# A change to a kernel

A Trainium2 kernel in Tile. Each change is traced through the code before it is run; then its result is given, and at the end why.

## The inputs

From the reference program:

~~~python
kernel_name = 'mk_early_fusion_d2_tok_img256_23ad08'
~~~

The reference program's inputs, by name, type and shape:

~~~text
x: float32 [16, 1, 336, 336]
txt: float32 [16, 128, 256]
L0_tok_conv_w: float32 [4, 1, 2, 2]
L0_tok_conv_b: float32 [4]
L0_tok_wq: float32 [256, 256]
L0_tok_bq: float32 [256]
L0_tok_wk: float32 [256, 256]
L0_tok_bk: float32 [256]
L0_tok_wv: float32 [256, 256]
L0_tok_bv: float32 [256]
L0_tok_wo: float32 [256, 256]
L0_tok_bo: float32 [256]
L0_attn_w_qkv: float32 [768, 256]
L0_attn_b_qkv: float32 [768]
L0_attn_rel_pos: float32 [8, 127]
L0_attn_w_out: float32 [256, 256]
L0_attn_b_out: float32 [256]
L0_ffn_gate_w: float32 [256, 8]
L0_ffn_gate_b: float32 [8]
L0_ffn_W1: float32 [8, 256, 512]
L0_ffn_b1: float32 [8, 512]
L0_ffn_W2: float32 [8, 512, 256]
L0_ffn_b2: float32 [8, 256]
L1_attn_Wk1: float32 [256, 256]
L1_attn_bk1: float32 [256]
L1_attn_Wk2: float32 [256, 64]
L1_attn_bk2: float32 [64]
L1_attn_Wq1: float32 [256, 256]
L1_attn_bq1: float32 [256]
L1_attn_Wq2: float32 [256, 64]
L1_attn_bq2: float32 [64]
L1_attn_Wv: float32 [256, 256]
L1_attn_bv: float32 [256]
L1_attn_ln_w: float32 [256]
L1_attn_ln_b: float32 [256]
L1_attn_Wo: float32 [256, 256]
L1_attn_bo: float32 [256]
L1_ffn_W_ih: float32 [1024, 256]
L1_ffn_W_hh: float32 [1024, 256]
L1_ffn_b_ih: float32 [1024]
L1_ffn_b_hh: float32 [1024]
L1_ffn_W_lin: float32 [2, 256]
L1_ffn_b_lin: float32 [2]
L1_ffn_fw_att: float32 [1, 256]
L1_ffn_bw_att: float32 [1, 256]
~~~

## The kernel

This version passes the check below. Parts that the changes do not touch are left out, as marked.

~~~python
from contextlib import ExitStack
import numpy as np
import concourse.bass as bass
import concourse.tile as tile
from concourse import mybir
from concourse.masks import make_identity
from concourse._compat import with_exitstack
F32 = mybir.dt.float32
BF16 = mybir.dt.bfloat16
AF = mybir.ActivationFunctionType
ALU = mybir.AluOpType
AX = mybir.AxisListType
PSUM = bass.MemoryType.PSUM
D = 256
T = 569
NIMG = 441
NH = 8
E = 8
HID = 512
EPS = 1e-5
PI_BELOW = 3.1415925
ROUND = 12582912.0
NC = 9
COLS = NC * 128
_COL_WIDTHS = [
# ... lines 26 to 29 left out
COL = {}
# ... lines 31 to 34 left out
NCOL = _n
GROUPS = [[8, 0, 1, 2, 3, 4, 5, 6, 7]]
BLOCKS = [(0, 32)] + [(32 + 64 * i, 64) for i in range(8)] + [(544, 25)]
STEPS = 8
UNITS_OF = [[(u, min(STEPS, n - u)) for u in range(0, n, STEPS)] for _, n in BLOCKS]
RUNS = []
for _j, (_, _n) in enumerate(BLOCKS):
# ... lines 42 to 45 left out
TILE = 256
REGION = [8 * 128 * len(g) + TILE for g in GROUPS]
WHOLE = [(2 * 8 * 128 * len(g) - E * TILE // 2 + TILE - 1) // TILE for g in GROUPS]
TILES = [
    w + (2 * 8 * 128 * len(g) + E * (TILE // 2 - 1)) // (TILE // 2) - 2 * w for w, g in zip(WHOLE, GROUPS)
]
WPACK = 2 * HID + 4 + 4 * D + D
ROW = {n: i * D for i, n in enumerate(["bo", "b_out"])}
NROW = 2 * D
WIDE = D + 2
KEPT = 1 + 8 * NC * 128
EDGES = [110, 220, 330]
SPANS = [(0, 110), (111, 220), (221, 330), (331, 441)]
FLOW = {n: i * D for i, n in enumerate(["l1_bv", "l1_bo"])}
# ... lines 60 to 63 left out
NFLOW = FLOW["region"] + len(GROUPS) * E
def time_of_rows():
    seq = np.zeros(COLS, np.int64)
    tok = np.zeros(COLS, np.int64)
    for c in range(8):
        seq[c * 128 : (c + 1) * 128] = np.arange(128) // 64
        tok[c * 128 : (c + 1) * 128] = 32 + 64 * c + np.arange(128) % 64
    for s in range(2):
        at = 1024 + 64 * s
        seq[at : at + 64] = s
        tok[at : at + 64] = np.concatenate([544 + np.arange(25), np.full(7, -1), np.arange(32)])
    return seq, tok
UNITS = np.arange(D).reshape(4, 2, 32).transpose(1, 0, 2).reshape(-1)
ENGINES = {
    mybir.EngineType.PE, mybir.EngineType.DVE, mybir.EngineType.Activation, mybir.EngineType.Pool
}
COLUMN = 0.00169
TURN = 0.11
HOP = 0.06
OVERLAP = {"PE": 0.0, "DVE": 0.08, "ACT": 0.1, "POOL": 0.03}
DRAIN = 0.17
TO_TILES = {None: 0.0, "all": 0.0, "32": 0.11, "64": 0.15}
FROM_TILES = {None: 0.0, "all": 0.0, "32": 0.18, "64": 0.19}
SAME_TILES = 0.3
AHEAD = 1.0
STEP = {
# ... lines 90 to 103 left out
}
def uses(engine):
    return [engine[:-1], "+"] if engine[-1] == "+" else [engine]
class Stream:
    def __init__(self, steps, chain=False):
        self.steps, self.chain = steps, chain
        self.head, self.ready, self.over, self.rank = None, 0.0, False, 0
class Order:
    def __init__(self, usual=None):
        self.usual = usual
        self.free = dict.fromkeys(("PE", "DVE", "ACT", "POOL", "+"), 0.0)
        self.events, self.ends = {}, dict.fromkeys(STEP, 0.0)
        self.now, self.table, self.tiles, self.chosen = 0.0, None, None, None
        self.spare = 0.1
        self.forks, self.held, self.freed = [], set(), {}
    def mark(self, event, after=0.0):
        self.events[event] = self.now + after
    def fork(self, steps):
        s = Stream(steps)
        s.ready, s.rank = self.now + HOP, self.current.rank
        self.forks.append(s)
    def unlock(self, name):
        self.held.discard(name)
        self.freed[name] = self.now
    def past(self, event):
        return self.events.get(event, self.now + 1) <= self.now
    def advance(self, s):
        self.now, self.current = s.ready, s
        s.head = next(s.steps, None)
        s.over = s.head is None
        self.settle(s)
    def settle(self, s):
        while s.head is not None and s.head[0] in ("at", "lock", "pause", "rank"):
# ... lines 137 to 150 left out
    def blocked(self, s):
        return s.over or s.head[0] in ("at", "lock")
    def limits(self, s):
        free, ends, first = dict(self.free), dict(self.ends), {}
        names = list(STEP)
        at = names.index(s.head)
# ... lines 157 to 174 left out
        while self.forks or not all(s.over for s in (until or streams)):
# ... lines 176 to 198 left out
                    other = kind != self.tiles if engine == "PE" else kind not in (None, self.table)
                    if other:
                        us += 1.3 if engine != "PE" else FROM_TILES[self.tiles] + TO_TILES[kind]
# ... lines 202 to 232 left out
def kernel_body(ctx: ExitStack, tc: tile.TileContext, a: dict, out: bass.AP):
    nc = tc.nc
    NB = out.shape[0]
    NP = NB // 2
    const = ctx.enter_context(tc.tile_pool(name="const", bufs=1))
    ident = const.tile([128, 128], F32, name="ident")
    make_identity(nc, ident)
    cols = const.tile([128, NCOL], F32, name="cols")
    nc.sync.dma_start(cols, a["cols"])
    flow = const.tile([128, NFLOW], F32, name="flow")
    nc.scalar.dma_start(flow, a["flow"].to_broadcast([128, NFLOW]))
    mhalf = const.tile([128, NC], F32, name="mhalf")
    nc.vector.memset(mhalf, -0.5)
    def col(name, i=0, lo=0, hi=128):
        return cols[lo:hi, COL[name] + i : COL[name] + i + 1]
    def row(name, n=D, lo=0, hi=128):
        return rows[lo:hi, ROW[name] : ROW[name] + n]
    def frow(name, n=D, at=0):
        return flow[:, FLOW[name] + at : FLOW[name] + at + n]
    first_part = ExitStack()
    hp = first_part.enter_context(tc.tile_pool(name="hp", bufs=1))
    ps = first_part.enter_context(tc.tile_pool(name="first_ps", bufs=1, space=PSUM))
    rows = hp.tile([128, NROW], F32, name="rows")
    nc.scalar.dma_start(rows, a["rows"].to_broadcast([128, NROW]))
    def load_kxn(pool, name, k, n, eng=None):
        t = pool.tile([128, k, n], F32, name=name)
        (eng or nc.sync).dma_start(t, a[name].rearrange("(k p) n -> p k n", p=128))
        return t
    def place_of(name, slot):
        return ps.tile([128, 512], F32, name=name, tag=f"first{slot}", bufs=1)
    taps = {}
    def load_taps(b):
        taps[b] = hp.tile([128, 4, 2, NIMG], F32, name=f"taps{b}", tag="taps", bufs=2)
        nc.sync.dma_start(taps[b], a["taps"][b].rearrange("p (i k t) -> p i k t", i=4, k=2))
    NG = len(GROUPS)
    dram = ctx.enter_context(tc.tile_pool(name="dram", bufs=1, space=bass.MemoryType.DRAM))
    HD = [dram.tile([128, NC, D], F32, name=f"HD{p}") for p in range(NP)]
    XS = [dram.tile([E * r + TILE, WIDE], F32, name=f"XS{g}") for g, r in enumerate(REGION)]
    YT = dram.tile([3 * KEPT + max(TILES) * TILE, D], F32, name="YT")
    route = tc.alloc_tile_pool(name="route", bufs=1, side="right")
    tiling = tc.alloc_tile_pool(name="tiling", bufs=1, side="right")
    share = route.tile([128, NP, 2, NC], F32, name="share")
    slot = route.tile([128, NP, 2, NC], F32, name="slot")
    place0 = route.tile([128, 1, E], F32, name="place0")
    before = route.tile([128, E, E], F32, name="before")
    strict = route.tile([128, 128], F32, name="strict")
    ones = route.tile([128, 128], F32, name="ones")
    between = route.tile([128, 1], F32, name="between")
    zeros = route.tile([128, TILE // 128, WIDE], F32, name="zeros")
    gw = route.tile([128, 2, E], F32, name="gw")
    def fill(g, ins):
        tc.declare_no_dep(ins.ins, group=f"fill{g}", reason="rows apart")
        tc.add_to_no_dep_group(f"fill{g}", ins.ins)
    def keep(ins):
        tc.declare_no_dep(ins.ins, group="kept rows", reason="rows apart")
        tc.add_to_no_dep_group("kept rows", ins.ins)
    first = Order()
    H, XN, LG, made = {}, {}, {}, []
    CHUNKS = [7, 0, 1, 2, 3, 4, 5, 6, 8]
    PARTS = [(p, 0, NC) for p in range(NP - 1)] + [(NP - 1, lo, hi) for lo, hi in ((0, 4), (4, 7), (7, NC))]
    WINDOWS = 4
    ROWS, XNS = 18, 4
    xns = {}
    def unit(n):
        p, i = divmod(n, NC)
        return (p, CHUNKS[i]) if p < NP - 1 else (p, i)
    def rows_of(p, c):
        while len(made) >= ROWS:
            before = ("normed", *made[len(made) - ROWS])
            if before in first.events:
                break
            yield "at", before
        made.append((p, c))
        H[p, c] = hp.tile([128, D + E + 1], F32, name=f"h{p}_{c}", tag="h", bufs=ROWS)
        return H[p, c]
# ... lines 308 to 322 left out
    def setup():
        load_taps(0)
        edges = tmp.tile([128, 4, NB, 6], F32, name="edges")
        nc.scalar.dma_start(edges, a["edges"].rearrange("p (i b x) -> p i b x", i=4, b=NB))
        ew = tmp.tile([128, 5, 6], F32, name="ew")
        nc.scalar.dma_start(ew, a["edge_w"].rearrange("p (i x) -> p i x", i=5))
        wq = load_kxn(tmp, "tok_wq", 2, D)
        wk = load_kxn(tmp, "tok_wk", 2, D)
# ... lines 331 to 337 left out
        wmask = tmp.tile([128, 64], F32, name="wmask")
# ... lines 339 to 358 left out
        part = tmp.tile([128, NB, 6], F32, name="edge_part")
# ... lines 360 to 394 left out
        for m in range(2):
            mm = place_of(f"wout_t{m}", 5)
            woutT = tmp.tile([128, 2, 128], F32, name=f"woutT{m}")
# ... lines 398 to 407 left out
        for name in ("bv", "vb", "ob"):
            every[name] = tmp.tile([128, 2, 128], F32, name=f"{name}_every")
# ... lines 410 to 423 left out
        nc.vector.tensor_copy(win_b[:, D:], mm[:, D : D + E])
    def wait_for_units(p, kind="token", units=range(7)):
        for c in units:
            yield "at", (kind, p, c)
    def features():
        for b in range(NB):
            if b > 3:
                yield from wait_for_units(b // 2 - 2)
            fT = fTs[b] = wk.tile([128, 2, NIMG], F32, name=f"fT{b}", tag="fT", bufs=4)
            src = taps.pop(b)
# ... lines 434 to 451 left out
    def projections():
        for b in range(NB):
            p, s = divmod(b, 2)
            yield "at", ("features", b)
            if p:
                yield from wait_for_units(p - 1)
            fT = fTs[b]
            for m in range(2):
# ... lines 460 to 474 left out
            V = TV[s] = wk.tile([128, 4, D], F32, name=f"tV{b}", tag=f"tV{s}", bufs=1)
# ... lines 476 to 494 left out
    def tokens(slot):
        last = NIMG - 384
        for n in range(slot, 7 * NP, 2):
# ... lines 498 to 501 left out
            for m in range(2):
                yield "PE", 0.76, "64"
# ... lines 504 to 508 left out
            top = wk.tile([128, 1], F32, name=f"ttop{n}", tag=f"ttop{slot}", bufs=1)
            yield "DVE", 0.61
            nc.vector.tensor_reduce(top, sc[:, :NIMG], AX.X, ALU.max, negate=True)
            P = wk.tile([128, NIMG], F32, name=f"tP{n}", tag=f"tP{slot}", bufs=1)
            share_ = wk.tile([128, 1], F32, name=f"tsum{n}", tag=f"tsum{slot}", bufs=1)
# ... lines 514 to 522 left out
            PT = wk.tile([128, 4, 128], F32, name=f"tPT{n}", tag=f"tPT{slot}", bufs=1)
            yield "ACT", 0.5
            nc.scalar.copy(PT[:, :3, :], pt[:, :3, :])
            yield "ACT", 0.28
            nc.scalar.copy(PT[:last, 3, :], pt[:last, 3, :])
            mm = place_of(f"tav{n}", 4 + slot)[:, :D]
            for t in range(4):
                m = min(128, NIMG - 128 * t)
                yield "PE", 0.44, "64"
# ... lines 532 to 543 left out
            for q, i in to:
# ... lines 545 to 547 left out
                )
            first.mark(("token", p, c))
    def norm(h, to, name, slot):
        st = wk.tile([128, 6], F32, name=f"{name}_st", tag=f"st{slot}", bufs=1)
        yield "DVE", 0.43
        nc.vector.bn_stats(st, h[:, :D])
        mv = wk.tile([128, 2], F32, name=f"{name}_mv", tag=f"mv{slot}", bufs=1)
        yield "DVE", 0.18
        nc.vector.bn_aggr(mv, st)
        rstd = wk.tile([128, 1], F32, name=f"{name}_rstd", tag=f"rstd{slot}", bufs=1)
        yield "POOL", 0.85 if name[0] == "r" else 1.28
        over = mv[:, 1:2]
        nc.gpsimd.tensor_scalar(over, over, EPS, None, ALU.add)
        nc.gpsimd.tensor_tensor(rstd, over, mhalf[:, :1], ALU.pow)
        if name[0] == "w":
            nc.gpsimd.tensor_tensor(h[:, D + E :], over, half, ALU.pow)
        yield "DVE+", 0.5
        nc.vector.tensor_scalar(to, h[:, :D], mv[:, 0:1], rstd, ALU.subtract, ALU.mult)
        return rstd
    def norms():
        for n in range(NC * NP):
            p, c = unit(n)
            if n >= XNS:
                yield "at", ("turned", *unit(n - XNS))
            yield "at", ("token", p, min(c, 6)) if c != 7 else ("text", p)
            xn = xns[p, c] = wk.tile([128, D], F32, name=f"wxn{p}_{c}", tag="wxn", bufs=XNS)
            yield from norm(H[p, c], xn, f"w{p}_{c}", "w")
            first.mark(("columns", p, c))
    def sent_rows(p, c, h, slot):
        if p not in XN:
            if p > 1:
                yield "at", ("sent", p - 2)
            if p not in XN:
                LG[p] = wk.tile([128, NC, E], F32, name=f"LG{p}", tag="LG", bufs=2)
                XN[p] = xnp.tile([128, NC, WIDE], F32, name=f"XN{p}", tag="XN", bufs=2)
                yield "POOL", 0.2
                nc.gpsimd.tensor_copy(XN[p][:, :, D], cols[:, COL["row"] + NC * p : COL["row"] + NC * (p + 1)])
        rstd = yield from norm(h, XN[p][:, c, :D], f"r{p}_{c}", slot)
        yield "DVE", 0.19
        nc.vector.scalar_tensor_tensor(
            LG[p][:, c, :], h[:, D : D + E], rstd, frow("gate_b", E), ALU.mult, ALU.add
        )
        first.mark(("normed", p, c))
    def half_of_keys(u, kb, qk, rows, engine):
        for r in rows:
            own = slice(32 * r, 32 * r + 32)
            yield engine, 0.4
            (nc.scalar.copy if engine == "ACT" else nc.vector.tensor_copy)(
                kb[own, :, :, r, :], qk[own, 1].rearrange("p m (w x) -> p m w x", w=2)
            )
        first.mark(("keys", u, engine))
    def windows(slot):
        kb, vb = KB[slot], VB[slot]
        for n in range(slot, NC * NP, WINDOWS):
# ... lines 602 to 609 left out
            xT = wk.tile([128, 2, 128], F32, name=f"wxT{u}", tag=f"wxT{slot}", bufs=1)
# ... lines 611 to 614 left out
            for m in range(2):
                for j in range(2):
                    for k in range(2):
                        yield "PE", 0.25
# ... lines 619 to 622 left out
            q = wk.tile([128, 2, 128], F32, name=f"wq{u}", tag=f"wq{slot}", bufs=1)
# ... lines 624 to 640 left out
            S = wk.tile([128, NH, 64], F32, name=f"wS{u}", tag=f"wS{slot}", bufs=1)
# ... lines 642 to 656 left out
            for k in range(2):
                yield "PE", 0.06, "64"
# ... lines 659 to 663 left out
            top = wk.tile([128, NH], F32, name=f"wtop{u}", tag=f"wtop{slot}", bufs=1)
            yield "DVE", 0.68
            nc.vector.tensor_reduce(top, S, AX.X, ALU.max)
            yield "DVE", 0.2
# ... lines 668 to 670 left out
            for odd in range(2):
                own = slice(64 * odd, 64 * odd + 64)
                yield "ACT", 0.4
                nc.scalar.copy(
                    vb[own, :, :, odd, :], v[own].rearrange("p w (g d) -> p w g d", g=4)
                )
            yield "POOL+", 1.06
            nc.gpsimd.tensor_tensor(S, S, top.unsqueeze(2).to_broadcast([128, NH, 64]), ALU.subtract)
            yield "ACT", 0.63
            nc.scalar.activation(S, S, AF.Exp)
            rs = wk.tile([128, NH], F32, name=f"wrs{u}", tag=f"wrs{slot}", bufs=1)
# ... lines 682 to 693 left out
            PT = wk.tile([128, 4, 128], F32, name=f"wPT{u}", tag=f"wPT{slot}", bufs=1)
# ... lines 695 to 707 left out
            AT = wk.tile([128, 2, 128], F32, name=f"wAT{u}", tag=f"wAT{slot}", bufs=1)
# ... lines 709 to 720 left out
    def routing():
        for p, lo, hi in PARTS:
# ... lines 723 to 726 left out
            red = wk.tile([128, n], F32, name=f"red{u}", tag="red", bufs=1)
# ... lines 728 to 739 left out
            gt = wk.tile([128, n, E, E], F32, name=f"gt{u}", tag="gt", bufs=1)
            eq = wk.tile([128, n, E, E], F32, name=f"eq{u}", tag="eq", bufs=1)
# ... lines 742 to 751 left out
            rank = wk.tile([128, n, E], F32, name=f"rank{u}", tag="rank", bufs=1)
            yield "DVE", 0.75
            nc.vector.tensor_reduce(rank, gt, AX.X, ALU.add)
            picked = wk.tile([128, 2, n, E], F32, name=f"picked{u}", tag="picked", bufs=1)
            one, two = picked[:, 0], picked[:, 1]
            both = wk.tile([128, n, E], F32, name=f"both{u}", tag="both", bufs=1)
# ... lines 758 to 761 left out
            ahead = wk.tile([128, n + 1, E], F32, name=f"ahead{u}", tag="ahead", bufs=1)
# ... lines 763 to 774 left out
            place = wk.tile([128, n, E], F32, name=f"place{u}", tag="place", bufs=1)
# ... lines 776 to 781 left out
            part = wk.tile([128, 2, n, E], F32, name=f"part{u}", tag="part", bufs=1)
# ... lines 783 to 796 left out
            at = wk.tile([128, 2, n], mybir.dt.int32, name=f"at{u}", tag="at", bufs=3)
# ... lines 798 to 800 left out
    def send(p, lo, hi, at):
        for c in range(lo, hi):
            for i in range(2):
                yield "POOL", 1.27
                fill(0, nc.gpsimd.indirect_dma_start(
                    out=XS[0],
                    out_offset=bass.IndirectOffsetOnAxis(ap=at[:, i, c - lo : c - lo + 1], axis=0),
                    in_=XN[p][:, c, :], in_offset=None,
                ))
                nc.gpsimd.memset(between, 0.0)
        if hi == NC:
            first.mark(("sent", p))
    with tc.manual_schedule(engines=ENGINES):
        wqkv = hp.tile([128, 2, 3 * D], F32, name="wqkv")
        wout = hp.tile([128, 2, D + E], F32, name="wout")
        rel = hp.tile([128, NH, 64], F32, name="rel")
        relm = hp.tile([128, NH, 64], F32, name="relm")
        QK = hp.tile([128, 2, D], F32, name="QK")
        VO = hp.tile([128, 2, D], F32, name="VO")
        qb = hp.tile([128, 2], F32, name="qb")
        tok_b = hp.tile([128, D], F32, name="tok_b")
        win_b = hp.tile([128, D + E], F32, name="win_b")
        half = hp.tile([128, 1], F32, name="half")
        mixed = hp.tile([128, NB, 2, len(EDGES)], F32, name="mixed")
        QT = [hp.tile([128, 2, 448], F32, name=f"tQ{s}") for s in range(2)]
        KB = [hp.tile([128, 2, 2, 4, 64], F32, name=f"KB{i}") for i in range(WINDOWS)]
        VB = [hp.tile([128, 2, 4, 2, 32], F32, name=f"VB{i}") for i in range(WINDOWS)]
        fTs, TV = {}, [None, None]
        with tc.tile_pool(name="tok_w", bufs=1) as tmp:
            setup()
        wk = first_part.enter_context(tc.tile_pool(name="first", bufs=1))
        xnp = tc.alloc_tile_pool(name="sent", bufs=1, side="right")
# ... lines 833 to 838 left out
    HB = [dram.tile([128, D], F32, name=f"HB{p}") for p in range(NP)]
    HF = [dram.tile([NB, n, D], F32, name=f"HF{j}") for j, (_, n) in enumerate(BLOCKS)]
    XCD = [dram.tile([8, NB, n, 96], F32, name=f"XCD{j}") for j, (_, n) in enumerate(BLOCKS)]
    XO_AT = [NB * (BLOCKS[0][1] + 4 * at) * 64 for at, _ in BLOCKS]
    XOD = dram.tile([XO_AT[-1] + 4 * NB * BLOCKS[-1][1] * 64], F32, name="XOD")
    def own_part(block):
        n = BLOCKS[block][1]
        v = XOD[XO_AT[block] : XO_AT[block] + 4 * NB * n * 64]
        return v.rearrange("(q b t x) -> q b t x", q=4, b=NB, x=64)
    def own_and_ahead(j, u, n):
        row = BLOCKS[j][1] * 64
        v = XOD[XO_AT[j] - NB * row + 64 * u :]
        return bass.AP(v.tensor, v.offset, [[NB * row, 4], [row, 2 * NB], [1, n * 64]])
    PHD = dram.tile([128, 2, NP * 128], F32, name="PHD")
    VD = dram.tile([128, NP, D], F32, name="VD")
    PD = dram.tile([128, sum(map(len, UNITS_OF)), D], F32, name="PD")
    ls = ctx.enter_context(tc.tile_pool(name="lstm", bufs=1))
    ps = ctx.enter_context(tc.tile_pool(name="flow_ps", bufs=1, space=PSUM))
    Whh = ls.tile([128, 2, 4 * D], F32, name="W_hh")
    wl = ls.tile([128, 2, 128], F32, name="wl")
    lin = ls.tile([128, 2, 2], F32, name="lin")
    shut = ls.tile([128, 1], F32, name="shut")
    weights = ls.tile([128, 3, 2], F32, name="weights")
    begins = {n: ls.tile([128, NB * (n + 1)], F32, name=f"begins{n}") for n in {n for _, _, n in RUNS}}
    XC = [ls.tile([128, STEPS, 96], F32, name=f"xc{i}") for i in range(2)]
    XO = [ls.tile([128, STEPS, 64], F32, name=f"xo{i}") for i in range(2)]
    nil = ls.tile([128, 96], BF16, name="nil")
    GC = ps.tile([128, 512], F32, name="gates")
    GO = ps.tile([128, 512], F32, name="out_gate")
    XS_OF = [ls.tile([128, 2, 2 * STEPS, 2 * NB], F32, name=f"X{i}") for i in range(4)]
    one3 = ls.tile([128, 128], BF16, name="one3")
    lstm_b = ls.tile([128, 4 * D], F32, name="lstm_b")
    bias3 = {n: ls.tile([128, 2, D], BF16, name=f"{n}3") for n in ("l1_bv", "l1_bo")}
    bg = ExitStack()
    l1w = bg.enter_context(tc.tile_pool(name="l1w", bufs=1))
    Wih = l1w.tile([128, 2, 4 * D], F32, name="W_ih")
    l1 = {n: l1w.tile([128, 2, D], F32, name=n) for n in ("Wk1", "Wq1", "Wv", "Wo")}
    l1["W2"] = l1w.tile([128, 2, 2, 64], F32, name="W2")
    masks = l1w.tile([128, 2, 128], F32, name="masks")
    none = l1w.tile([128, 1], F32, name="none")
    S = [l1w.tile([128, 2, 2, D], F32, name=f"S{p}") for p in range(0, NP, 2)]
    def cell_columns(w):
        return w.rearrange("p (i r) -> p i r", i=2)[:, :, :384].rearrange("p i (a x) -> p i a x", a=4)
    def out_columns(w):
        return w.rearrange("p (i r) -> p i r", i=2)[:, :, 384:]
    def prepare(mo):
        yield "at", ("tile", 0, 1)
        def kxn(n):
            return a[n].rearrange("(k p) n -> p k n", p=128)
        lb = S[0].rearrange("p i k d -> p (i k d)")
        nc.sync.dma_start(lin, kxn("W_lin"))
        for t, of in ((lstm_b, 0), (lb, 1)):
# ... lines 891 to 898 left out
        yield "at", ("tile", 0, 12)
# ... lines 900 to 910 left out
        for i, of, by in ((0, weights[:, 0, :], 0.5), (1, by_unit[1], -0.5), (2, by_unit[1], 0.5)):
# ... lines 912 to 934 left out
        for n, t in bias3.items():
# ... lines 936 to 938 left out
            pieces = mo.tile([1, 3, D], BF16, name=n + "_pieces", tag="pieces", bufs=1)
# ... lines 940 to 955 left out
    def product(out, lhsT, rhs, start, stop):
        for m in range(0, out.shape[0], 32):
            own = slice(m, min(m + 32, out.shape[0]))
            nc.tensor.matmul(out[own], lhsT[:, own], rhs, start=start, stop=stop)
    def bank(name, slot):
        return ps.tile([128, 512], F32, name=name, tag=f"bank{slot}", bufs=1)
    plan = Order(usual="32")
    def experts(g, mo, slots):
        NT, whole, most = TILES[g], WHOLE[g], E * REGION[g]
        bounded = "counts are bounded by the number of rows"
        behind = tiling.tile([128, E], mybir.dt.int32, name=f"behind{g}", tag="behind", bufs=1)
        nc.vector.tensor_copy(behind, place0[:, g, :])
        _, at = nc.values_load_multi_w_load_instructions(
            behind[0:1, :], engines=[mybir.EngineType.Activation], min_val=0, max_val=most - TILE,
            skip_runtime_bounds_check_because=bounded,
        )
        between_ = tiling.tile([128, E], F32, name=f"between{g}", tag="between", bufs=1)
# ... lines 973 to 977 left out
        count = tiling.tile([128, E], F32, name=f"count{g}", tag="count", bufs=1)
# ... lines 979 to 981 left out
        warm = tiling.tile([128, 1], F32, name=f"warm{g}", tag="warm", bufs=1)
        nc.scalar.activation(warm, count[:, :1], AF.Gelu)
        plan.table = "gelu"
        half = TILE // 2
        halves = tiling.tile([128, E], F32, name=f"halves{g}", tag="halves", bufs=1)
        need = tiling.tile([128, E], F32, name=f"need{g}", tag="need", bufs=1)
        for to, x, by, off in (
            (halves, count, 1.0 / half, 0.5 - 0.5 / half), (need, halves, 0.5, -0.25)
        ):
# ... lines 991 to 993 left out
        end = tiling.tile([128, E + 1], F32, name=f"end{g}", tag="end", bufs=1)
        nc.vector.memset(end[:, 0:1], 0.0)
        nc.vector.tensor_tensor_scan(end[:, 1:], ones[:, :E], need, 0.0, ALU.mult, ALU.add)
        past = tiling.tile([128, NT, E], F32, name=f"past{g}", tag="past", bufs=1)
        expert = tiling.tile([128, NT], F32, name=f"expert{g}", tag="expert", bufs=1)
        first = tiling.tile([128, NT], F32, name=f"first{g}", tag="first", bufs=1)
        where = tiling.tile([128, 2, NT], mybir.dt.int32, name=f"where{g}", tag="where", bufs=1)
# ... lines 1001 to 1021 left out
        used = tiling.tile([128, E + 1], F32, name=f"used{g}", tag="used", bufs=1)
        begin = tiling.tile([128, E + 1], F32, name=f"begin{g}", tag="begin", bufs=1)
        left = tiling.tile([128, E], F32, name=f"left{g}", tag="left", bufs=1)
# ... lines 1025 to 1047 left out
        spare = tiling.tile([128, 2, NT], F32, name=f"spare{g}", tag="spare", bufs=1)
# ... lines 1049 to 1052 left out
        def planned(i, lo, hi, top):
            return nc.values_load_multi_w_load_instructions(
                where[0:1, i, lo:hi], engines=[mybir.EngineType.SP], min_val=0, max_val=top,
                skip_runtime_bounds_check_because=bounded,
            )[1]
        loaded, bufs = [], slots + 1
        def rows_in(j):
            return 2 if j < whole else 1
# ... lines 1061 to 1064 left out
        def weights(j, e=None):
            e = planned(1, j, j + 1, E - 1)[0] if e is None else e
            w = mo.tile([128, WPACK], F32, name=f"w{g}_{j}", tag="w", bufs=bufs)
            nc.sync.dma_start(w, a["wpack"][bass.ds(e, 1)].rearrange("e p n -> (e p) n"))
            return w
        def load(n, w=None):
            j = order[n]
            at = planned(0, j, j + 1, most)[0]
            xs = mo.tile([128, 2, WIDE], F32, name=f"xs{g}_{j}", tag="xs", bufs=bufs)
            n = rows_in(j)
            nc.sync.dma_start(
                xs[:, :n, :], XS[g][bass.ds(at, 128 * n), :].rearrange("(i p) d -> p i d", p=128)
            )
            loaded.append((xs, weights(j) if w is None else w))
# ... lines 1079 to 1081 left out
        def back_to_rows(j, ys, to):
            for i in range(rows_in(j)):
                yield "POOL", 1.27
                keep(nc.gpsimd.indirect_dma_start(
                    out=YT, out_offset=bass.IndirectOffsetOnAxis(ap=to[:, i : i + 1], axis=0),
                    in_=ys[:, i, :], in_offset=None,
                ))
                nc.gpsimd.memset(between, 0.0)
        def tiles(slot):
            for at, j in list(enumerate(order))[slot::slots]:
# ... lines 1092 to 1116 left out
                xT = mo.tile([128, 2, TILE], F32, name=f"xt{g}_{j}", tag=f"xt{slot}", bufs=1)
                xT = xT[:, :, : 128 * n]
                nc.vector.tensor_copy(xT, tr[:, :, : 128 * n])
                second = mo.tile([128, 2], F32, name=f"second{g}_{j}", tag=f"second{slot}", bufs=1)
# ... lines 1121 to 1125 left out
                to = mo.tile([128, 2], mybir.dt.int32, name=f"to{g}_{j}", tag=f"rows{slot}", bufs=2)
                yield "DVE", 0.2
                nc.vector.tensor_tensor(second[:, :n], second[:, :n], xs[:, :n, D], ALU.add)
                apart = mo.tile([128, 2], F32, name=f"apart{g}_{j}", tag=f"apart{slot}", bufs=1)
# ... lines 1130 to 1135 left out
                hT = mo.tile([128, 4, TILE], F32, name=f"hT{g}_{j}", tag=f"hT{slot}", bufs=1)
# ... lines 1137 to 1161 left out
                ys = mo.tile([128, 2, D], F32, name=f"ys{g}_{j}", tag=f"ys{slot}", bufs=2)
# ... lines 1163 to 1168 left out
    def copy(to, src, scale=None, bias=None):
        if plan.chosen == "DVE":
            if scale is None:
                nc.vector.tensor_copy(to, src)
            else:
                nc.vector.tensor_scalar(to, src, scale, bias, ALU.mult, ALU.add)
        elif scale is None:
            nc.scalar.copy(to, src)
        else:
            nc.scalar.activation(to, src, AF.Identity, scale=scale, bias=bias)
    last_kept, last_state = {}, {}
    def stats(src, name, slot, scale=None):
        n = src.shape[1]
        mv = wk.tile([128, 2, 2], F32, name=name + "_mv", tag=f"mv{slot}", bufs=1)
        st = wk.tile([128, 2, 6], F32, name=name + "_st", tag=f"st{slot}", bufs=1)
# ... lines 1184 to 1189 left out
        rstd = wk.tile([128, 2], F32, name=name + "_rstd", tag=f"rstd{slot}", bufs=1)
# ... lines 1191 to 1200 left out
    def norm(src, mv, rstd, name, slot):
        xn = wk.tile([128, 2, D], F32, name=name, tag=f"xn{slot}")
        if name[0] == "r":
            less = wk.tile([128, 2], F32, name=name + "_less", tag=f"less{slot}", bufs=1)
            yield "DVE", 0.17
            nc.vector.scalar_tensor_tensor(
                less, mv[:, :, 0], -1.0, rstd, ALU.mult, ALU.mult
            )
            for c in range(src.shape[1]):
                yield "DVE/ACT", 0.54, 0.46
                copy(xn[:, c, :], src[:, c, :], rstd[:, c : c + 1], less[:, c : c + 1])
            return xn
        for c in range(src.shape[1]):
            yield "DVE+", 0.42
            nc.vector.tensor_scalar(
                xn[:, c, :], src[:, c, :], mv[:, c, 0:1], rstd[:, c : c + 1],
                ALU.subtract, ALU.mult,
            )
        return xn
    def turn(xn, name, slot, n=2):
        tr = bank(name, slot)[:, : 256 * n].rearrange("p (k n) -> p k n", k=2)
        for c in range(n):
            for k in range(2):
                yield "PE", TURN, "all"
                nc.tensor.transpose(
                    tr[:, k, c * 128 : (c + 1) * 128], xn[:, c, k * 128 : (k + 1) * 128], ident
                )
        return tr
    def front(p, c, n, at, slot):
        u = f"{p}_{c}"
        both = slice(at, at + 2)
        if slot in last_kept:
            yield "at", last_kept[slot]
        last_kept[slot] = ("kept", p, c)
        h = wk.tile([128, 2, D], F32, name=f"fh{u}", tag=f"fh{slot}")
# ... lines 1236 to 1238 left out
        for j in range(2):
            y = wk.tile([128, 2, D], F32, name=f"yg{u}_{j}", tag=f"yg{slot}_{j}")
# ... lines 1241 to 1254 left out
        mv, rstd = yield from stats(h, f"f{u}", slot)
        xn = yield from norm(h, mv, rstd, f"fxn{u}", slot)
        tr = yield from turn(xn, f"ftr{u}", slot)
        xT = wk.tile([128, 2, 256], F32, name=f"fxT{u}", tag=f"xT{slot}")
# ... lines 1259 to 1261 left out
        for name in ("k", "q"):
            e = bank(f"e{name}{u}", slot).rearrange("p (k n) -> p k n", k=2)
            g[name] = wk.tile([128, 2, 256], F32, name=f"g{name}{u}", tag=f"g{name}{slot}")
# ... lines 1265 to 1294 left out
        y = wk.tile([128, 2, 256], F32, name=f"fy{u}", tag=f"xn{slot}")
# ... lines 1296 to 1317 left out
    def kept(p, c, at, slot, hb, h, mv, rstd):
        more = wk.tile([128, 2, 2], F32, name=f"more{p}_{c}", tag=f"more{slot}")
# ... lines 1320 to 1334 left out
    def add_to_state(p, c, u, slot, S2, kT, V, at):
        for s in range(2):
            if c == 8:
                own = wk.tile([128, 2, D], F32, name=f"own{u}_{s}", tag=f"own{slot}")
# ... lines 1339 to 1356 left out
    def back(p, c, batch, at, slot, late=False):
# ... lines 1358 to 1372 left out
        w = wk.tile([128, 2, 128], F32, name=f"w{u}", tag=f"w{slot}")
# ... lines 1374 to 1395 left out
        if c8:
            h = wk.tile([128, n, D], F32, name=f"bh{u}", tag=f"bh{slot}")
# ... lines 1398 to 1419 left out
        mv, rstd = yield from stats(r, f"r{u}", slot, col("isq", c))
        xn = yield from norm(r, mv, rstd, f"rxn{u}", slot)
        tr = yield from turn(xn, f"rtr{u}", slot)
        nT = wk.tile([128, 2, 128 * n], F32, name=f"nT{u}", tag=f"nT{slot}")
# ... lines 1424 to 1442 left out
        else:
            h = wk.tile([128, n, D], F32, name=f"bh{u}", tag=f"bh{slot}")
# ... lines 1445 to 1455 left out
        mv, rstd = yield from stats(h, f"d{u}", slot)
        xn = yield from norm(h, mv, rstd, f"dxn{u}", slot)
        tr = yield from turn(xn, f"dtr{u}", slot, n)
        xT = wk.tile([128, 2, 128 * n], F32, name=f"dxT{u}", tag=f"xT{slot}")
        yield "DVE/ACT", 0.35 * n, 0.3 * n
        copy(xT, tr)
        for i in range(2 * n):
# ... lines 1463 to 1472 left out
            xp = wk.tile([128, 512], F32, name=f"xp{u}_{i}", tag=f"xp{slot}", bufs=2)
# ... lines 1474 to 1488 left out
    BATCHES = [(c, p0, late) for c, late in [(8, False)] + [(c, False) for c in range(8)] + [(8, True)]
               for p0 in (0, 4)]
    batches = {}
    def batch_of(n):
        if n not in batches:
            batches[n] = (
                wk.tile([128, 2, 512], F32, name=f"PHI{n}", tag="PHI", bufs=2),
                wk.tile([128, 4, D], F32, name=f"V{n}", tag="V", bufs=2),
                wk.tile([128, 4, D], F32, name=f"hb{n}", tag="hb", bufs=2),
            )
        return batches[n]
    def fronts(slot):
        for n, (c, p0, late) in enumerate(BATCHES):
# ... lines 1502 to 1518 left out
    def backs(slot):
        for n, (c, p0, late) in enumerate(BATCHES):
            if late:
                for other in range(2):
                    yield "at", ("back", n - 2, other)
                if n not in batches:
                    PHI, V, _ = batch_of(n)
# ... lines 1526 to 1533 left out
    UNITS_ALL = [(j, u, n) for j, units in enumerate(UNITS_OF) for u, n in units]
    hidden = {}
    tail = {"stored": 0, "at": 0}
    run_of = {(j, u): r for r, (j, u, _) in enumerate(RUNS)}
    sums = {}
    def steps():
        act = ls.tile([128, 4 * 32], F32, name="act_init", tag="act", bufs=3)
        nc.vector.memset(act[:, 96:], 0.0)
        before, begun, loaded, read = None, {}, set(), {}
        def load(k):
            j, u, n = UNITS_ALL[k]
            loaded.add(k)
            nc.sync.dma_start(
                XC[k % 2][:, :n, :], XCD[j][:, :, u : u + n, :].rearrange("a b t x -> (a b) t x")
            )
            nc.sync.dma_start(
                XO[k % 2][:, :n, :].rearrange("p t x -> p (t x)"), own_and_ahead(j, u, n)
            )
            plan.mark(("loaded", k), 4.0)
        def clear(g, n, last):
            for q in range(4):
                nc.tensor.matmul(
                    g[32 * q : 32 * q + 32, :n], nil[:, :32], nil[:, :n], start=True, stop=last
                )
        def begin(k, t):
            yield "input"
            begun[k, t] = nc.scalar.copy(GC[:, :96], XC[k % 2][:, t, :])
            ordered_by_products(begun[k, t], read.pop(0, None))
        def begin_out(k, t):
            yield "out input"
            begun[k, t, 1] = nc.scalar.copy(GO[:, :64], XO[k % 2][:, t, :])
            ordered_by_products(begun[k, t, 1], read.pop(1, None))
        def ordered_by_products(ins, other):
            if other is not None and before is not None:
                tc.declare_no_dep(
                    ins.ins, other.ins, reason="a product between them waits for the first"
                )
            return ins
        def ready(k):
            n = 2 * UNITS_ALL[k][0]
            return [("back", n + i, slot) for i in range(2) for slot in range(2)]
        for k, (j, u, n) in enumerate(UNITS_ALL):
# ... lines 1576 to 1589 left out
            X = hidden[r][:, :, u - RUNS[r][1] :, :]
            for t in range(n):
# ... lines 1592 to 1630 left out
                to = ls.tile([128, 64], F32, name=f"to{at}", tag="to", bufs=3)
# ... lines 1632 to 1638 left out
                ab = ls.tile([128, 2, 32], F32, name=f"ab{at}", tag="ab", bufs=2)
# ... lines 1640 to 1644 left out
                act = ls.tile([128, 4 * 32], F32, name=f"act{at}", tag="act", bufs=3)
# ... lines 1646 to 1649 left out
                cT = ls.tile([128, 2 * NB], F32, name=f"cT{at}", tag="cT", bufs=2)
# ... lines 1651 to 1657 left out
                th = ls.tile([128, 2, NB], F32, name=f"th{at}", tag="th", bufs=2)
# ... lines 1659 to 1662 left out
                toT = ls.tile([128, 2, 2 * NB], F32, name=f"toT{at}", tag="toT", bufs=2)
# ... lines 1664 to 1675 left out
    def sums_of(r, j, u, n, X):
        m, units = NB * min(n, STEPS), -(-n // STEPS)
        hf = ls.tile([128, 2, D], F32, name=f"hf{r}", tag="hf", bufs=3)
        nc.sync.dma_start(hf[:m, :units, :].rearrange("p i d -> p (i d)"), by_rows(HF[j], u, n))
        logit = ps.tile([128, 512], F32, name=f"fin{r}", tag="fin", bufs=1)
# ... lines 1681 to 1687 left out
        w = ls.tile([128, 2, NB, n + 1], F32, name=f"w{r}", tag="w2", bufs=1)
        yield "ACT", 0.2
        if r:
            m_, before = sums[r - 1]
            nc.scalar.copy(w[:, :, :, 0], before[:, :, :, m_])
        else:
            nc.scalar.activation(w[:, :, :, 0], X[:, :, 0, :], AF.Identity, scale=0.0)
# ... lines 1695 to 1700 left out
        before = ls.tile([128, 2, NB, n + 1], F32, name=f"sum{r}", tag="sum", bufs=2)
        sums[r] = n, before
        for k in range(2):
            yield "DVE+", 0.1 + 0.0025 * NB * (n + 1)
            nc.vector.tensor_tensor_scan(
                before[:, k].rearrange("p b t -> p (b t)"), begins[n],
                w[:, k].rearrange("p b t -> p (b t)"), 0.0, ALU.mult, ALU.add,
            )
        y = ls.tile([128, 2, NB, n], F32, name=f"y{r}", tag="y", bufs=1)
        for k in range(2):
            yield "DVE+", 0.14 + 0.0022 * NB * n
            nc.vector.scalar_tensor_tensor(
                y[:, k], before[:, k, :, :n], weights[:, 0, k : k + 1],
                X[:, k].rearrange("p t b -> p b t"), ALU.mult, ALU.add,
            )
# ... lines 1716 to 1719 left out
        turned = ps.tile([128, 512], F32, name=f"turned{r}", tag="fin", bufs=1)
        turned = turned.rearrange("p (i k x) -> p i k x", i=2, k=2)
        for i in range(units):
            for k in range(2):
                yield "PE", TURN, "all"
                nc.tensor.transpose(
                    turned[:m, i, k, :],
                    y[:, k].rearrange("p b (t i) -> p i (b t)", i=units)[:, i, :], ident,
                )
        yield "DVE", 0.69 if units > 1 else 0.42
        o = hf[:, :units, :]
        if "O" in tail:
            o = tail["O"][:, tail["at"] : tail["at"] + units, :]
        for i in range(units):
            nc.vector.tensor_tensor(
                by_q(o[:m, i, :]), turned[:m, i].rearrange("p k (q x) -> p q k x", q=4),
                by_q(hf[:m, i, :]), ALU.add,
            )
        if "O" not in tail:
            nc.sync.dma_start(PD[:, tail["at"] : tail["at"] + units, :], o)
            tail["stored"] += units
        tail["at"] += units
    def by_rows(v, u, n):
        v = v[:, u : u + n, :]
        return v if n <= STEPS else v.rearrange("b (t i) d -> b t (i d)", i=n // STEPS)
    def by_q(v):
        return v.rearrange("p (q k x) -> p q k x", q=4, k=2)
    def all_sums():
        for r, (j, u, n) in enumerate(RUNS):
            yield "at", ("steps", r)
            yield from sums_of(r, j, u, n, hidden.pop(r)[:, :, :, NB:])
            plan.mark(("sums", r))
    with tc.manual_schedule(engines=ENGINES):
        mo = tc.alloc_tile_pool(name="moe", bufs=1)
# ... lines 1754 to 1757 left out
        wk = bg.enter_context(tc.tile_pool(name="pha", bufs=1))
        for i in (2, 3):
            keys_of[i] = [
                wk.tile([128, 2, 128], F32, name=f"kT{i}_{s}", tag=f"kT{i}_{s}") for s in range(2)
# ... lines 1762 to 1766 left out
        op = ctx.enter_context(tc.tile_pool(name="out", bufs=1))
        tail["O"] = op.tile([128, sum(map(len, UNITS_OF)), D], F32, name="O")
# ... lines 1769 to 1773 left out
    all_rows = op.tile([128, 2, NB, STEPS], F32, name="all_rows")
# ... lines 1775 to 1779 left out
    last = ps.tile([128, 512], F32, name="last", tag="fin", bufs=1)
    last = last.rearrange("p (i k x) -> p i k x", i=2, k=2)
# ... lines 1782 to 1785 left out
    T1 = op.tile([128, D], F32, name="T1")
    nc.vector.tensor_copy(by_q(T1), last[:, 0].rearrange("p k (q x) -> p q k x", q=4))
    O, at, done = tail["O"], 0, 0
    for r, (j, u, n) in enumerate(RUNS):
        units, t0 = -(-n // STEPS), BLOCKS[j][0] + u
        if n == 1:
            nc.vector.tensor_copy(by_q(T1[:NB]), last[:NB, 1].rearrange("p k (q x) -> p q k x", q=4))
            nc.vector.tensor_tensor(O[:NB, at, :], O[:NB, at, :], T1[:NB], ALU.add)
        elif at == done:
            done = min(at + (2 if at < 4 else 4 if at < 16 else 8), sum(-(-n // STEPS) for _, _, n in RUNS if n > 1))
            nc.vector.tensor_tensor(
                O[:, at:done, :], O[:, at:done, :],
                T1.unsqueeze(1).to_broadcast([128, done - at, D]), ALU.add,
            )
        (nc.sync, nc.scalar)[r % 2].dma_start(
            by_rows(out, t0, n),
            O[: NB * min(n, STEPS), at : at + units, :].rearrange("p i d -> p (i d)"),
        )
        at += units
def layouts(i):
    f = {k: np.asarray(v) for k, v in i.items()}
# ... lines 1807 to 1821 left out
    at = np.arange(64)[:, None] - np.arange(64)[None, :] + 63
    a["rel"] = f["L0_attn_rel_pos"][:, at].transpose(1, 0, 2)
    a["gate_w"] = f["L0_ffn_gate_w"]
    def chunks(w):
        return w.reshape(E, -1, 128, w.shape[2]).transpose(0, 2, 1, 3).reshape(E, 128, -1)
# ... lines 1827 to 1832 left out
    def gates(w):
        w = w.reshape(4, 4, 2, 32, -1)
        cell = w[:3].transpose(1, 2, 0, 3, 4).reshape(2, 384, -1)
        return np.concatenate([cell, w[3].reshape(2, 128, -1)], 1).reshape(4 * D, -1)
# ... lines 1837 to 1842 left out
    def put(name, v):
        cols[:, COL[name] : COL[name] + v.shape[1]] = v
    def split(v):
        return v.reshape(-1, 128).T
    def every(v):
        return np.repeat(v.reshape(1, -1), 128, 0)
# ... lines 1849 to 1859 left out
    half = np.arange(128) % 64 // 16
# ... lines 1861 to 1865 left out
    half = np.arange(128) % 64
# ... lines 1867 to 1888 left out
def kernel(**inputs):
# ... lines 1890 to 1894 left out
    args = {
        n[3:]: nc.dram_tensor(n, v.shape, mybir.dt.from_np(v.dtype), kind="ExternalInput").ap()
        for n, v in arrays.items()
    }
    out = nc.dram_tensor("out_0", (nb, T, D), F32, kind="ExternalOutput").ap()
# ... lines 1900 to 1904 left out
~~~

## The check

Each version is built for the chip and then run in the instruction-level simulator with its race detector on. The run must end, and the outputs must be finite and agree with the reference within bounds. A version can fail by a data race, a semaphore race, a deadlock, NaN or inf, wrong values, a read of memory that it has not written, or a refusal by the build. The simulator fills memory that was never written with NaN and refuses most reads of bytes that still belong to an earlier tile. Tile gives a tile its slot at its first write; tiles of one tag take their slots in the order in which the code first writes them, while other ready work may be reordered; a deadlock over slots is found when the kernel is built.

## Change 1, to the kernel above

~~~diff
--- before.py
+++ after.py
@@ -500,7 +500,7 @@
                 yield "at", ("values", 2 * p + s)
             sc = place_of(f"tsc{n}", 4 + slot)
             for m in range(2):
-                yield "PE", 0.76, "64"
+                yield "PE", 0.745, "64"
                 for s in range(2):
                     nc.tensor.matmul(
                         sc[64 * s : 64 * s + 64, :NIMG], QT[s][:, m, 64 * c : 64 * c + 64],
@@ -528,7 +528,7 @@
             mm = place_of(f"tav{n}", 4 + slot)[:, :D]
             for t in range(4):
                 m = min(128, NIMG - 128 * t)
-                yield "PE", 0.44, "64"
+                yield "PE", 0.46, "64"
                 for s in range(2):
                     nc.tensor.matmul(
                         mm[64 * s : 64 * s + 64, :], PT[:m, t, 64 * s : 64 * s + 64],
@@ -551,19 +551,22 @@
         st = wk.tile([128, 6], F32, name=f"{name}_st", tag=f"st{slot}", bufs=1)
         yield "DVE", 0.43
         nc.vector.bn_stats(st, h[:, :D])
-        mv = wk.tile([128, 2], F32, name=f"{name}_mv", tag=f"mv{slot}", bufs=1)
+        mv = wk.tile([128, 2], F32, name=f"{name}_mv", tag=f"mv{slot}", bufs=3 if slot == "w" else 1)
         yield "DVE", 0.18
         nc.vector.bn_aggr(mv, st)
         rstd = wk.tile([128, 1], F32, name=f"{name}_rstd", tag=f"rstd{slot}", bufs=1)
-        yield "POOL", 0.85 if name[0] == "r" else 1.28
+        yield "POOL", 0.9
         over = mv[:, 1:2]
         nc.gpsimd.tensor_scalar(over, over, EPS, None, ALU.add)
         nc.gpsimd.tensor_tensor(rstd, over, mhalf[:, :1], ALU.pow)
         if name[0] == "w":
-            nc.gpsimd.tensor_tensor(h[:, D + E :], over, half, ALU.pow)
-        yield "DVE+", 0.5
+            first.fork(deviation(h, over))
+        yield "DVE+", 0.46
         nc.vector.tensor_scalar(to, h[:, :D], mv[:, 0:1], rstd, ALU.subtract, ALU.mult)
         return rstd
+    def deviation(h, over):
+        yield "POOL", 0.6
+        nc.gpsimd.tensor_tensor(h[:, D + E :], over, half, ALU.pow)
     def norms():
         for n in range(NC * NP):
             p, c = unit(n)
@@ -583,7 +586,7 @@
                 yield "POOL", 0.2
                 nc.gpsimd.tensor_copy(XN[p][:, :, D], cols[:, COL["row"] + NC * p : COL["row"] + NC * (p + 1)])
         rstd = yield from norm(h, XN[p][:, c, :D], f"r{p}_{c}", slot)
-        yield "DVE", 0.19
+        yield "DVE", 0.25
         nc.vector.scalar_tensor_tensor(
             LG[p][:, c, :], h[:, D : D + E], rstd, frow("gate_b", E), ALU.mult, ALU.add
         )
@@ -591,7 +594,7 @@
     def half_of_keys(u, kb, qk, rows, engine):
         for r in rows:
             own = slice(32 * r, 32 * r + 32)
-            yield engine, 0.4
+            yield engine, 0.46 if engine == "ACT" else 0.53
             (nc.scalar.copy if engine == "ACT" else nc.vector.tensor_copy)(
                 kb[own, :, :, r, :], qk[own, 1].rearrange("p m (w x) -> p m w x", w=2)
             )
@@ -615,7 +618,7 @@
             for m in range(2):
                 for j in range(2):
                     for k in range(2):
-                        yield "PE", 0.25
+                        yield "PE", 0.225
                         nc.tensor.matmul(
                             qk[:, j, m, :], wqkv[:, k, D * j + 128 * m : D * j + 128 * m + 128],
                             xT[:, k, :], start=(k == 0), stop=(k == 1),
@@ -655,7 +658,7 @@
                             start=(k == 0), stop=(k == 1),
                         )
             for k in range(2):
-                yield "PE", 0.06, "64"
+                yield "PE", 0.087, "64"
                 for w in range(2):
                     own = slice(64 * w, 64 * w + 64)
                     nc.tensor.matmul(
@@ -664,13 +667,13 @@
             top = wk.tile([128, NH], F32, name=f"wtop{u}", tag=f"wtop{slot}", bufs=1)
             yield "DVE", 0.68
             nc.vector.tensor_reduce(top, S, AX.X, ALU.max)
-            yield "DVE", 0.2
+            yield "DVE", 0.22
             nc.vector.scalar_tensor_tensor(
                 h[:, D : D + E], vg[:, D : D + E], h[:, D + E :], win_b[:, D:], ALU.mult, ALU.add
             )
             for odd in range(2):
                 own = slice(64 * odd, 64 * odd + 64)
-                yield "ACT", 0.4
+                yield "ACT", 0.47
                 nc.scalar.copy(
                     vb[own, :, :, odd, :], v[own].rearrange("p w (g d) -> p w g d", g=4)
                 )
@@ -1535,7 +1538,7 @@
     hidden = {}
     tail = {"stored": 0, "at": 0}
     run_of = {(j, u): r for r, (j, u, _) in enumerate(RUNS)}
-    sums = {}
+    sums, waiting, LATE = {}, [], 3
     def steps():
         act = ls.tile([128, 4 * 32], F32, name="act_init", tag="act", bufs=3)
         nc.vector.memset(act[:, 96:], 0.0)
@@ -1685,7 +1688,13 @@
                 logit.rearrange("p (t b) -> p t b", b=NB), wl[:, k, :], X[:, k],
                 start=(k == 0), stop=(k == 1),
             )
-        w = ls.tile([128, 2, NB, n + 1], F32, name=f"w{r}", tag="w2", bufs=1)
+        late = r >= len(RUNS) - LATE
+        if late:
+            w = op.tile([128, 2, NB, n + 1], F32, name=f"w{r}")
+            before_ = op.tile([128, 2, NB, n + 1], F32, name=f"sum{r}")
+        else:
+            w = ls.tile([128, 2, NB, n + 1], F32, name=f"w{r}", tag="w2", bufs=1)
+            before_ = ls.tile([128, 2, NB, n + 1], F32, name=f"sum{r}", tag="sum", bufs=2)
         yield "ACT", 0.2
         if r:
             m_, before = sums[r - 1]
@@ -1698,7 +1707,7 @@
                 w[:, k, :, 1:].rearrange("p b t -> p t b"),
                 logit.rearrange("p (t b) -> p t b", b=NB), shut, X[:, k], ALU.is_gt, ALU.mult,
             )
-        before = ls.tile([128, 2, NB, n + 1], F32, name=f"sum{r}", tag="sum", bufs=2)
+        before = before_
         sums[r] = n, before
         for k in range(2):
             yield "DVE+", 0.1 + 0.0025 * NB * (n + 1)
@@ -1706,6 +1715,14 @@
                 before[:, k].rearrange("p b t -> p (b t)"), begins[n],
                 w[:, k].rearrange("p b t -> p (b t)"), 0.0, ALU.mult, ALU.add,
             )
+        at = tail["at"]
+        tail["at"] += units
+        finish = rows_of_sums(r, n, m, units, at, hf, w, before, X)
+        if late:
+            waiting.append(finish)
+        else:
+            yield from finish
+    def rows_of_sums(r, n, m, units, at, hf, w, before, X):
         y = ls.tile([128, 2, NB, n], F32, name=f"y{r}", tag="y", bufs=1)
         for k in range(2):
             yield "DVE+", 0.14 + 0.0022 * NB * n
@@ -1729,16 +1746,15 @@
         yield "DVE", 0.69 if units > 1 else 0.42
         o = hf[:, :units, :]
         if "O" in tail:
-            o = tail["O"][:, tail["at"] : tail["at"] + units, :]
+            o = tail["O"][:, at : at + units, :]
         for i in range(units):
             nc.vector.tensor_tensor(
                 by_q(o[:m, i, :]), turned[:m, i].rearrange("p k (q x) -> p q k x", q=4),
                 by_q(hf[:m, i, :]), ALU.add,
             )
         if "O" not in tail:
-            nc.sync.dma_start(PD[:, tail["at"] : tail["at"] + units, :], o)
+            nc.sync.dma_start(PD[:, at : at + units, :], o)
             tail["stored"] += units
-        tail["at"] += units
     def by_rows(v, u, n):
         v = v[:, u : u + n, :]
         return v if n <= STEPS else v.rearrange("b (t i) d -> b t (i d)", i=n // STEPS)
@@ -1797,6 +1813,11 @@
                 O[:, at:done, :], O[:, at:done, :],
                 T1.unsqueeze(1).to_broadcast([128, done - at, D]), ALU.add,
             )
+        if at >= 8 and waiting:
+            for finish in waiting:
+                for _ in finish:
+                    pass
+            waiting.clear()
         (nc.sync, nc.scalar)[r % 2].dma_start(
             by_rows(out, t0, n),
             O[: NB * min(n, STEPS), at : at + units, :].rearrange("p i d -> p (i d)"),
~~~

### Trace

1. The hunks, in order.
- `tokens`: two PE cost figures (0.745, 0.46); no operand touched.
- `norm`: tag `mvw` goes to `bufs=3`. The Pool write of `h[:, D + E :]` moves into a forked stream `deviation`. Cost figures change.
- `sent_rows`, `half_of_keys`, `windows`: cost figures only, around the read of `h[:, D + E :]`.
- `sums, waiting, LATE = {}, [], 3`: new names.
- `sums_of`: for the last three runs `w` and `before_` come from pool `op`; otherwise from tags `w2` and `sum`, whose `tile()` call moves up.
- `sums_of` is split: `at` is taken early, and `rows_of_sums` is run at once or put on `waiting`. It touches `hf` (3 slots), `y`, PSUM tag `fin`, `O`, `PD`, `X`.
- Final loop: `waiting` is drained at the first trip with `at >= 8`.

2. The cost figures set the order in which the streams trace their instructions. Data edges follow trace order, so a figure matters where an event does not pin writer before reader. That is tested in steps 3 and 4.

3. Is `h[:, 264]` traced as written before `windows` reads it? The writer is now `nc.gpsimd.tensor_tensor(h[:, D + E :], over, half, ALU.pow)` in a fork. `first.mark(("columns", p, c))` no longer follows it in one stream. The fork is ready at `self.now + HOP`, 0.06 after the Pool pair of 0.9. The reader `scalar_tensor_tensor(h[:, D : D + E], vg[...], h[:, D + E :], ...)` comes after the transposes of `xn`, eight PE steps of 0.225 (1.8), the score products and a reduce of 0.68. The fork would have to be passed over on Pool for more than 3 units while competing with steps of 0.9 to 1.27. The choice among ready streams is in `run`, which is left out. The printed figures give the write a wide lead but no event.

4. Is `over` still live when the fork reads it? `over = mv[:, 1:2]` belongs to its own tile `w{p}_{c}_mv`, released after all its accessors. Unit 0 takes slot one, unit 1 slot two, unit 2 slot three, and unit 3 needs unit 0's slot. Its `bn_aggr` is traced after three more rounds of 0.43 + 0.18 + 0.9 + 0.46, about 5.9 units. A fork delayed that long would put a DVE write ahead of the Pool read it needs. The operands are SBUF on GpSimd, with `half` unchanged.

5. Does `op` exist when a late run starts? `op = ctx.enter_context(tc.tile_pool(name="out", bufs=1))` stands at line 1767, followed by four lines left out. `tail["O"]` is set there and `sums_of` has a branch for `"O" in tail`, so some runs are traced after it. `PD` and `tail["stored"]` serve the early runs, traced while the background streams still run. The blocks give 4 + 64 + 4 = 72 units. The background work ends before the LSTM reaches its last blocks, since `ready(k)` makes each block's steps follow its `back` events. The last three runs cover block 9. The split point itself is left out.

6. Tags in `op`: names `w{r}` and `sum{r}` differ per run, so each has a slot. A run has at most 16 steps (`hf` holds 2 units) and `NB * STEPS` fills 128 rows, so NB = 16. One tile is at most 2 × 16 × 17 × 4 = 2176 bytes; six are at most 13056 bytes, beside `O` at 72 × 1024 = 73728. The pool `bg` lines near 1763 to 1766 are left out, so no total can be formed.

7. The chain of sums. Run r reads `before[:, :, :, m_]` of `sums[r - 1]`. With R runs, R-3 reads `sum{R-4}` from tag `sum`, and R-2 and R-1 read `op` tiles written by the scan that is still inline. The non-late `tile()` call moves earlier, but a slot is given at the first write, the same scan as before.

8. Slots held by the deferral. `hf{R-3}`, `hf{R-2}`, `hf{R-1}` stay live until the drain: three tiles, `bufs=3`. `hf{R-3}` needs the slot of `hf{R-6}`, finished inline. The count fits exactly. Tag `fin` has one slot, and the first writes go `turned{R-4}`, `fin{R-3}`, `fin{R-2}`, `fin{R-1}`, `last`, then three `turned`. Each `logit` is last read by the `is_gt` write of `w`, still inline.

9. Does `last` block the deferred `turned`? `last` is read by the `T1` copy before the loop, and again by `tensor_copy(by_q(T1[:NB]), last[:NB, 1]...)` on the trip with `n == 1`. That copy overwrites `T1[:NB]`, so it cannot precede the broadcast adds; `done` also excludes runs with `n == 1`. Block 9 has 25 = 8 + 8 + 8 + 1 steps, so this trip is the last, at unit 71. `last` therefore has a reader traced at the end of the loop.

10. The drain happens at `at >= 8`, long before unit 71. It traces `y`, then the transposes into `turned{R-3}` with tag `fin`, then the DVE add that reads `turned`. `turned{R-3}` can take the only `fin` slot only when `last` is released, which needs the copy of trip 71. That copy writes `T1[:NB]` after the broadcast adds that read `T1` (write after read). With `done` running 2, 4, 8, 12, 16, 24, ..., 64, 71, the add over `O[:, 64:71, :]` reads `T1`, and it reads and writes units that `rows_of_sums` of runs R-3 and R-2 wrote earlier in the trace.

11. The cycle: the write of `turned{R-3}` needs the release of `last`; the release needs the copy into `T1[:NB]`; the copy follows the add over units 64 to 70; the add follows the write `by_q(o[:m, i, :])` of run R-3; that write reads `turned{R-3}`. Run R-3 ends at or before unit 70 and R-2 ends at unit 70, so the add on 64:71 covers at least R-2's units, whose `turned` queues on the same tag. Reordering of ready work cannot break it, as every edge is a data or slot dependence.

12. Remaining places. `X` comes from the four fixed `XS_OF` tiles and no step follows the last run, so the deferred reads see their data. `at` equals the old `tail["at"]`. Drain before the stores of late units holds, as 8 is below 64.

13. Weighing. The slot cycle on `fin` holds on every schedule, given that the single-step run is last, and should be found at build. Below it rank a late run traced before `op` exists, a space refusal from 13 KiB more, and the unpinned fork of step 3, all only possible. The forecast is a deadlock reported by the build.

Verdict before the run: it deadlocks (chance of passing: 6 in 100).

### Result

The version deadlocked.

~~~text
DeadlockException: Deadlock detected!
Tile y35_56642 (needed by I-56643, InstTensorScalarPtr from kernel.py::1729) is waiting for a slot of tag 'y' of pool 'lstm' (bufs=1); all of that tag's slots are held by y34_56630.
Tile turned34_56635 (needed by I-56636, InstMatmult from kernel.py::1742) is waiting for a slot of tag 'fin' of pool 'flow_ps' (bufs=1); all of that tag's slots are held by last_56615.
If the tiles on a line above must be live at the same time, raise bufs= for their tag or give some of them another tag.
  line 1921, in kernel: with tile.TileContext(nc) as tc:
~~~

## Trying a fix

Steps 9 to 11 found this cycle. The message ties to it: `turned34` waits for the one `fin` slot held by `last`, and `y35` waits for `y34`, which those transposes still read. A repair must keep `last` off `fin`; the finished LSTM's `GC` offers a bank without more PSUM or SBUF.

~~~diff
--- before.py
+++ after.py
@@ -1794,5 +1794,5 @@
             weights[:, 2, k : k + 1], None, ALU.mult,
         )
-    last = ps.tile([128, 512], F32, name="last", tag="fin", bufs=1)
+    last = GC
     last = last.rearrange("p (i k x) -> p i k x", i=2, k=2)
     for k in range(2):
~~~

With `last` in `GC`, tag `fin` passes from the logit of the last run to three `turned` tiles, each freed by its add, and `y` follows in turn. `GC` has the same shape, and its last gate reads precede the final sums, so tracked dependences order the new transposes. No space is added. What remains open is the left-out writes of `last`, a late use of `GC`, and the cost-driven fork of the deviation write that the deadlock hid. Chance of passing: 83 in 100.

The patched version passed the check.

The run confirms that with `last` in `GC` the slot cycle is gone; the patched version was not run on a chip. The patch cures the fault for the check and keeps all of the change; `last` now follows the accesses of `GC`. "A repair must keep `last` off `fin`" is false: copying `last[:NB, 1]` out before the drain would also release the slot. That the gates are finished by then rested on left-out lines.

## Why change 1 failed

By the message, a new tile of a tag waits while an earlier tile holds the slot. Tile releases a tile only after all of its accesses. A one-slot tag therefore deadlocks when a reader of the holder depends on the result of the tile that waits. In the original kernel the late copy from `last` was safe, because every `turned` was written and read before `last` took the slot.

On a chip. The build stops while the instructions are being ordered, so no program exists and nothing reaches a chip.

The trace in hindsight. Steps 9 to 11 decided it.

Step 4 overstates one margin: "A fork delayed that long" takes 5.9, which runs from unit 0's `bn_aggr`. From the end of the Pool step it is 0.46 + 2 × 1.97 + 0.43, about 4.8. Step 5 miscounts: `op` is followed by the `tail["O"]` line and then five left-out lines, 1769 to 1773, not four. Its reason from `ready(k)` reaches only block 9: block 8 names batches 16 and 17, and only block 9 names the last two, 18 and 19. Step 3's range of competing Pool steps, 0.9 to 1.27, omits the 0.2 step in `sent_rows` and the 0.6 steps of other forks.

Steps 3, 5 and 6, the last place of the single-step run in step 9, and the source of `X` in step 12 rested on left-out lines. The message shows that `op` existed, since the drain was traced. The patched version keeps the fork, the `op` tiles and three `hf` slots, so the space fits and the fork's write came in time under these cost figures; no run of the fork under other figures is shown.

To carry over. When work that allocates from a one-slot tag is deferred to a later point, list every reader of the tile that holds the slot at that point. Check that none of them depends on the deferred work's result, directly or through a chain of other dependences, such as a write-after-read on a reused tile.
